# Batched attention followed by a top-2 mixture-of-experts feed-forward

A Trainium2 kernel in raw Bass, and a series of changes to it. Each change is traced through the code, then its result is given.

Each engine runs its own instruction stream over the same sequence of slots, with unrolled slots at both ends and a hardware loop over batch pairs between them. A slot works on several batches at once: statistics, query/key parts and row maxima for later batches, scores and exponentials for the current one, and normalisation, routing and scattering for earlier ones. After the slots, the vector engine builds the table `tab` of 128-row expert tiles, and the engines run T tiles of up projection, `Silu` gating and down projection with weights split into two parts. The PSUM buffers `misc`, `up`, `hTp` and `ob` are shared between stages. Counting semaphores order every hand-over, and the variable `reader` tells the tensor engine which count must be reached before `misc` may be overwritten.

## The inputs

The reference program's inputs, by name, type and shape:

~~~text
x: float32 [16, 128, 512]
ctx_2048: float32 [16, 128, 512]
itok_B_779_1933: int32 [16]
L0_ffn_gate_w: float32 [8, 512]
L0_ffn_w1: float32 [8, 1024, 512]
L0_ffn_w2: float32 [8, 512, 1024]
L0_ffn_w3: float32 [8, 1024, 512]
~~~

## The kernel

This version passes the check below. Parts that the changes do not touch are left out, as marked.

~~~python
from contextlib import ExitStack
import numpy as np
import concourse.bass as bass
from concourse import mybir
ALU = mybir.AluOpType
ACT = mybir.ActivationFunctionType
F32 = mybir.dt.float32
BF16 = mybir.dt.bfloat16
I32 = mybir.dt.int32
U32 = mybir.dt.uint32
AX_X = mybir.AxisListType.X
P = 128
LOOP_FIRST, LOOP_LAST = 2, 6
LEAD = 4
ENGINE_STEPS = {"prep": 14, "z": 4, "route_a": 6, "route_b": 5}
class Batch:
    def __init__(self, pair, parity, low, high):
        self.pair, self.parity = pair, parity
        self.low, self.high = low, high
    @property
    def n(self):
        return self.pair * 2 + self.parity
    def plus(self, k):
        p = self.parity + k
        return Batch(self.pair + p // 2, p % 2, self.low + k, self.high + k)
    def within(self, first, last):
        inside = first <= self.low and self.high <= last
        assert inside or self.high < first or self.low > last
        return inside
class Steps:
    def __init__(self, wait, sem, index, each):
        self.wait, self.sem, self.index, self.each, self.done = wait, sem, index, each, 0
    def step(self, instruction):
        self.done += 1
        instruction.then_inc(self.sem, 1)
        self.wait(self.sem, self.index * self.each + self.done)
    def end(self):
        assert self.done == self.each, (self.done, self.each)
def build(nc, x, ctx_kv, lengths, wpack, gate_t, out):
    B, HD, L = x.shape
    LK = ctx_kv.shape[2]
    H = 8
    DH = HD // H
    E, _, WLEN = wpack.shape
    D = L
    I = WLEN // (3 * D // P)
    KD, KI = D // P, I // P
    assert WLEN == KD * I * 2 + KI * D and HD == P and L == LK == 512
    SCALE = 1.0 / (64 ** 0.5 * float(np.log(20)))
    EPS = 1e-5
    TOK = B * P
    REG = TOK + P
    T = (2 * TOK + E * (P - 1)) // P
    CH = 1024
    NCH = WLEN // CH
    KROWS, MROW = 6 * DH, 6 * DH
    pd = nc.dram_tensor("parts_dram", [B, 2, P, 6, L], BF16, kind="Internal").ap()
    zs = nc.dram_tensor("slots_dram", [E * REG, D], F32, kind="Internal").ap()
    ys = nc.dram_tensor("expert_out_dram", [T * P, D], F32, kind="Internal").ap()
    sums_dram = nc.dram_tensor("sums_dram", [B, H, L], F32, kind="Internal").ap()
    recips_dram = nc.dram_tensor("recips_dram", [B, H, L], F32, kind="Internal").ap()
    maxima_dram = nc.dram_tensor("maxima_dram", [B, 2, H * L], BF16, kind="Internal").ap()
    with ExitStack() as cx:
        def sb(name, shape, dt):
            return cx.enter_context(nc.sbuf_tensor(name, shape, dt))
        def pb(name, shape, dt=F32):
            return cx.enter_context(nc.psum_tensor(name, shape, dt))
        def sem(name):
            return cx.enter_context(nc.semaphore(name))
        xres = sb("xres", [P, B, L], F32)
        W = sb("W", [P, 2 * 2 * WLEN], BF16)
# ... lines 72 to 81 left out
        U = sb("U", [P, 11264], F32)
# ... lines 83 to 111 left out
        psc = sb("psc", [P, 4], F32)
        zsc = sb("zsc", [P, 4], F32)
        gw = sb("gw", [P, KD, E], F32)
        sorted8 = sb("sorted8", [P, E], F32)
        order8 = sb("order8", [P, E], U32)
        masks = sb("masks", [P, 2, E], F32)
        place = sb("place", [P, 3, E], F32)
        maskb = sb("maskb", [P, E], BF16)
        mask_sum = sb("mask_sum", [P, E], BF16)
        ltri = sb("ltri", [P, P], BF16)
        onesb = sb("onesb", [P, P], BF16)
        idx = sb("idx", [P, 2, 2], I32)
        tio_i = sb("tio_i", [P, T], I32)
        tio = sb("tio", [P, 2, T], F32)
        upto = sb("upto", [P, E, E], F32)
        tab = sb("tab", [P, 3, T], I32)
        etab = sb("etab", [P, 2, E], I32)
        fidx = sb("fidx", [P, B, 2], I32)
        gexp = sb("gexp", [P, B], F32)
        gate = sb("gate", [P, 2, B], F32)
        small = U[:, 8192:9216]
        t3 = U[:, 7168:7168 + T * (E - 1)].rearrange("p (t e) -> p t e", e=E - 1)
        c3 = U[:, 7680:7680 + 2 * B * E].rearrange("p (n e) -> p n e", e=E)
        k3 = U[:, 7936:7936 + E * B].rearrange("p (e k) -> p e k", k=B)
        tiles, cum, tbase, base, delta, zero_rows, total = (small[:, n * E:(n + 1) * E] for n in range(7))
        expt, row_t = small[:, 128:128 + T], small[:, 192:192 + T]
        at_base = small[:, 256:256 + 2 * B]
        xrow = U[:, 0:1024].rearrange("p (b d) -> p b d", b=2)
# ... lines 140 to 158 left out
        S = {n: sem(n) for n in names}
# ... lines 160 to 166 left out
        def slots(engine, body):
            for b in range(-3, 2 * LOOP_FIRST):
                body(Batch(b // 2, b % 2, b, b))
            with engine.Fori(LOOP_FIRST, LOOP_LAST) as i:
                for par in range(2):
                    body(Batch(i, par, 2 * LOOP_FIRST + par, 2 * LOOP_LAST - 2 + par))
            for b in range(2 * LOOP_LAST, B + 2):
                body(Batch(b // 2, b % 2, b, b))
        N_CONST = 10
        block = cx.enter_context(nc.Block())
        @block.sync
        def _(sp):
            sp.dma_start(len_i[:, :], lengths.partition_broadcast(P)).then_inc(S["len_in"], 16)
            sp.dma_start(gw[:, :, :], gate_t.rearrange("(k p) e -> p k e", p=P)).then_inc(S["gate_in"], 16)
            def reload(b, half_h):
                heads = slice(4 * half_h, 4 * half_h + 4)
                for n, stacked in enumerate((qs, ks)):
                    sp.dma_start(stacked[0:KROWS, b.parity, heads, :],
                                 pd[bass.ds(b.n, 1), n, 4 * DH * half_h:4 * DH * (half_h + 1)].rearrange(
                                     "o (h d) c q -> (o d c) h q", h=4)).then_inc(st_in[b.parity][half_h], 16)
            def store_parts(b, n):
                dst = pd[bass.ds(b.n, 1), n].rearrange("o p c q -> (o p) c q")
                src = parts[:, b.parity]
                for first, count, part in ((0, 3, 0), (3, 2, 1), (5, 1, 2)):
                    values = src[:, 0:count, :] if n == 0 else \
                        src[:, 3 + part:4 + part, :].to_broadcast([P, count, L])
                    sp.dma_start(dst[:, first:first + count, :], values).then_inc(S["pd_out"], 16)
# ... lines 194 to 262 left out
            def load_tile(t, par):
                r = sp.value_load(tab[0:1, 0, bass.ds(t, 1)], min_val=0, max_val=E * REG - P)
                sp.dma_start(xrow[:, par, :], zs[bass.ds(r, P), :]).then_inc(xrow_in[par], 16)
            def store_tile(t, par):
                sp.wait_ge(S["yb_ready"], t + 1)
                sp.dma_start(ys[bass.ds(t * P, P), :], yb[:, par, :]).then_inc(y_out[par], 16)
            load_tile(0, 0)
            load_tile(1, 1)
            with sp.Fori(0, (T - 3) // 2) as i:
                for par in range(2):
                    sp.wait_ge(S["xt_ps"], i * 2 + par + 1)
                    load_tile(i * 2 + par + 2, par)
                    store_tile(i * 2 + par, par)
            sp.wait_ge(S["xt_ps"], T - 2)
            load_tile(T - 1, 0)
            store_tile(T - 3, 0)
# ... lines 279 to 286 left out
        def _(pool):
            g = nc.gpsimd
            def hold(semaphore, value):
                pool.wait_ge(semaphore, value)
                g.nop().then_inc(S["pool_held"], 1)
            k = S["setup"]
            g.memset(ident[:, :], 0.0).then_inc(k, 1)
            g.memset(selu[:, :, :], 0.0).then_inc(k, 1)
            g.memset(selb[:, :], 0.0).then_inc(k, 1)
            g.memset(ltri[:, :], 1.0).then_inc(k, 1)
            g.memset(vt, 0.0).then_inc(k, 1)
            hold(k, 5)
            c = S["consts"]
            g.affine_select(out=ident[:, :], in_=ident[:, :], compare_op=ALU.not_equal, fill=1.0, base=0,
                            pattern=[[-1, P]], channel_multiplier=1).then_inc(c, 1)
            for gr in range(2):
                v = selu[:, gr, :].rearrange("p (h d) -> p h d", h=H)
                g.affine_select(out=v, in_=v, compare_op=ALU.not_equal, fill=1.0, base=128 * gr,
                                pattern=[[-32, H], [-1, DH]], channel_multiplier=1).then_inc(c, 1)
            v = selb[:, :].rearrange("p (h d) -> p h d", h=H)
            g.affine_select(out=v, in_=v, compare_op=ALU.not_equal, fill=1.0, base=0,
                            pattern=[[-1, H], [0, DH]], channel_multiplier=1).then_inc(c, 1)
            g.affine_select(out=ltri[:, :], in_=ltri[:, :], compare_op=ALU.is_gt, fill=0.0, base=0,
                            pattern=[[1, P]], channel_multiplier=-1).then_inc(c, 1)
            g.memset(onesb[:, :], 1.0).then_inc(c, 1)
            g.memset(vt[:, :, :, :, DH:DH + 1], 1.0).then_inc(c, 1)
            g.memset(nm[:, :, :], 0.0).then_inc(c, 1)
            g.memset(mhalf[:, :], -0.5).then_inc(c, 1)
            g.memset(zero[:, :], 0.0).then_inc(c, 1)
            g.iota(tio_i[:, :], pattern=[[1, T]], base=0, channel_multiplier=0).then_inc(S["numbered"], 1)
            hold(c, N_CONST)
            def high_low(steps, dst_hi, dst_lo, src, tmp=None, moving=False):
                if moving:
                    steps.step(g.tensor_tensor(dst_hi, src, zero[:, :].to_broadcast(src.shape), ALU.add))
                else:
                    steps.step(g.tensor_scalar(dst_hi, src, 1.0, 0.0, ALU.mult, ALU.add))
                steps.step(g.tensor_tensor(tmp if tmp is not None else dst_lo, src, dst_hi, ALU.subtract))
            def split_chunk(dst_half, col, n, n_pair, par, moving=False):
                steps = Steps(hold, S["chunk_steps"], n, 2)
                hold(w_in[par], n_pair * 16 + 16)
                base = dst_half * half
                high_low(steps, W[:, bass.ds(col + base, CH)], W[:, bass.ds(col + (base + WLEN), CH)],
                         stage[:, par, :], moving=moving)
                steps.end()
            def slot(b):
                pbt = b.plus(2)
                if pbt.within(0, B - 1):
# ... lines 334 to 351 left out
                    st.end()
                    g.nop().then_inc(S["prep_done"], 1)
                if b.within(1, 1):
                    for n in range(2):
                        pool.dma_start(stage[:, n, :], wpack[0, :, n * CH:(n + 1) * CH]).then_inc(w_in[n], 16)
                if b.within(2, 1 + NCH):
# ... lines 358 to 362 left out
                    if b.within(1 + NCH, 1 + NCH):
                        g.nop().then_inc(S["w_ready"], 1)
                pv2 = b.plus(-2)
                if pv2.within(0, B - 1):
                    hold(S["idx_ready"], b.n - 1)
                    for a in range(2):
                        pool.indirect_dma_start(
                            out=zs[:, :], out_offset=bass.IndirectOffsetOnAxis(ap=idx[:, b.parity, a:a + 1], axis=0),
                            in_=z[:, b.parity, :], in_offset=None).then_inc(slots_out[b.parity], 16)
                pv = b.plus(-1)
                if pv.within(0, B - 1):
# ... lines 374 to 390 left out
            def expert(e, e_par, n0):
                for ch in range(2):
                    pool.dma_start(stage[:, ch, :], wpack[bass.ds(e, 1), :, ch * CH:(ch + 1) * CH].rearrange(
                        "o p c -> p (o c)")).then_inc(w_in[ch], 16)
                for ch in range(NCH):
                    split_chunk(e_par, ch * CH, n0 + ch, (n0 + ch - ch % 2) // 2 if isinstance(n0, int)
                                else e * (NCH // 2) + ch // 2, ch % 2)
                    if ch + 2 < NCH:
                        pool.dma_start(stage[:, ch % 2, :], wpack[bass.ds(e, 1), :, (ch + 2) * CH:(ch + 3) * CH]
                                       .rearrange("o p c -> p (o c)")).then_inc(w_in[ch % 2], 16)
                g.nop().then_inc(S["w_ready"], 1)
# ... lines 402 to 412 left out
            def gather(b, r):
                for a in range(2):
                    pool.indirect_dma_start(
                        out=gb[:, r, a, :], out_offset=None, in_=ys[:, :],
                        in_offset=bass.IndirectOffsetOnAxis(ap=fidx[:, b, a:a + 1], axis=0)) \
                        .then_inc(g_in[r], 16)
# ... lines 419 to 432 left out
                def exps(w, us_):
                    if not full:
                        return
                    for u in us_:
                        j, kk = u // 2, u % 2
                        if u == 0 and (w >= 2 or b.within(1, B - 1)):
                            act.wait_ge(S["pv_done"], b.n * 4 + (w - 1))
                        act.wait_ge(S["scores_ready"], b.n * 32 + (8 * w + u + 1))
                        s.activation(probs[:, w % 2, j, kk, :], sc[u % 2][:, :], ACT.Exp) \
                            .then_inc(S["exp_done"], 1)
                def take_out(bb, gr):
                    act.wait_ge(S["pv_done"], bb.n * 4 + 2 * gr + 2)
                    if bb.within(1, B - 1):
                        act.wait_ge(S["u_ready"], bb.n)
                        act.wait_ge(S["sums_out"], bb.n * 32)
                    s.activation(og[:, gr, :], ob[:, :], ACT.Copy).then_inc(S["og_ready"], 1)
# ... lines 449 to 481 left out
            def x_high(t, par):
                act.wait_ge(S["xt_ps"], t + 1)
                s.activation(xT[:, par, 0], misc[:, :].rearrange("p (k t) -> p k t", k=KD), ACT.Copy) \
                    .then_inc(S["xt_hi"], 1)
            def tile(t, par, first=False, last=False):
                if not first:
                    act.wait_ge(S["h_ready"], t * 2)
                for n in range(2):
                    act.wait_ge(S["up_ready"], t * 2 + n + 1)
                    s.activation(act_g[:, n * 512:(n + 1) * 512], up[n][0], ACT.Silu).then_inc(S["silu_done"], 1)
                if not last:
                    x_high(t + 1, 1 - par)
                act.wait_ge(S["ht_ps"], t + 1)
                for n in range(2):
                    s.activation(hT[:, par, 0, 4 * n:4 * n + 4, :], hTp[n][:, :].rearrange("p (k t) -> p k t", k=4),
                                 ACT.Copy).then_inc(S["ht_hi"], 1)
# ... lines 498 to 505 left out
        def _(dve):
# ... lines 507 to 518 left out
            st.end()
            def set_rows():
                v.memset(mask_sum[:, :], 0.0).then_inc(S["rows_set"], 1)
                v.memset(ks[96:128], 0.0).then_inc(S["rows_set"], 1)
                v.memset(qs[96:128], 0.0).then_inc(S["rows_set"], 1)
                dve.wait_ge(S["rows_set"], 3)
                v.memset(ks[96:98], 1.0).then_inc(S["rows_set"], 1)
                dve.wait_ge(S["rows_set"], 4)
            def slot(b):
                nb, pv, pv2, ahead2 = b.plus(1), b.plus(-1), b.plus(-2), b.plus(2)
                def maxima(ks_):
                    for i in ks_:
                        k = (i + LEAD) % 16
                        bb = nb if i + LEAD < 16 else ahead2
                        if not bb.within(0, B - 1):
                            continue
                        if k == 0 and bb.within(2, B - 1):
                            dve.wait_ge(S["mt_ready"], bb.n - 1)
                        dve.wait_ge(S["p1_ready"], bb.n * 16 + (k + 1))
                        v.tensor_reduce(nm[:, bb.parity, 2 * k:2 * k + 2],
                                        p1[k % 2][:, :].rearrange("p (c k) -> p c k", c=2), AX_X, ALU.max,
                                        negate=True).then_inc(S["p1_used"], 1)
                routes = pv2.within(0, B - 1)
                maxima(range(0, 2))
                if routes:
                    a_steps = Steps(dve.wait_ge, S["route_a_steps"], pv2.n, ENGINE_STEPS["route_a"])
                    dve.wait_ge(S["gate_ready"], b.n - 1)
                    two = experts2[:, bass.ds(pv2.n, 1), :].rearrange("p o a -> p (o a)")
                    v.nop().then_inc(S["dve_held"], 1)
                    a_steps.step(v.max(sorted8[:, :], misc[:, 0:E]))
                    v.nop().then_inc(S["dve_held"], 1)
                    a_steps.step(v.max_index(order8[:, :], sorted8[:, :], misc[:, 0:E]))
                    v.nop().then_inc(S["gate_used"], 1)
                maxima(range(2, 3))
                if routes:
# ... lines 554 to 559 left out
                    a_steps.end()
                    v.nop().then_inc(S["mask_ready"], 1)
                maxima(range(3, 7))
                if pv.within(0, B - 1):
                    dve.wait_ge(S["den_in"], b.n * 16)
                    if pv.within(1, B - 1):
                        dve.wait_ge(S["rec_out"], b.n * 16 - 16)
                    v.reciprocal(rden[:, :], den[:, :]).then_inc(S["rec_ready"], 1)
                if routes:
                    b_steps = Steps(dve.wait_ge, S["route_b_steps"], pv2.n, ENGINE_STEPS["route_b"])
                    dve.wait_ge(S["rank_ready"], b.n - 1)
                    b_steps.step(v.tensor_tensor(place[:, 2, :], misc[:, 0:E], first_rows[:, :], ALU.add))
                    v.nop().then_inc(S["rank_used"], 1)
                    b_steps.step(v.tensor_tensor(mask_sum[:, :], mask_sum[:, :], maskb[:, :], ALU.add))
                    b_steps.step(v.tensor_tensor(place[:, 0:2, :], masks[:, :, :],
                                                 place[:, 2, :].unsqueeze(1).to_broadcast([P, 2, E]), ALU.mult))
                if routes:
                    row = rows[:, bass.ds(pv2.n, 1), :].rearrange("p o a -> p (o a)")
                    b_steps.step(v.tensor_reduce(row, place[:, 0:2, :], AX_X, ALU.add))
                    if b.within(4, B + 1):
                        dve.wait_ge(slots_out[pv2.parity], pv2.pair * 32)
                    v.nop().then_inc(S["dve_held"], 1)
                    b_steps.step(v.tensor_copy(idx[:, b.parity, :], row))
                    b_steps.end()
                    v.nop().then_inc(S["idx_ready"], 1)
                maxima(range(7, 10))
                lb = b.plus(3)
                if lb.within(0, B - 1):
                    dve.wait_ge(loads[lb.parity], lb.pair * 32 + 32)
                    if lb.within(2, B - 1):
                        dve.wait_ge(S["prep_done"], b.n + 2)
                    if lb.within(1, B - 1):
                        dve.wait_ge(S["st1_ready"], b.n + 3)
                    v.bn_stats(st1[:, :], xres[:, bass.ds(lb.n, 1), :].rearrange("p o q -> p (o q)")) \
                        .then_inc(S["st1_steps"], 1)
                    dve.wait_ge(S["st1_steps"], b.n + 4)
                    v.nop().then_inc(S["dve_held"], 1)
                    v.bn_aggr(mv1[:, lb.parity, :], st1[:, :]).then_inc(S["st1_ready"], 1)
                if b.within(-2, -2):
                    set_rows()
                maxima(range(10, 12))
                if pv.within(0, B - 1):
                    dve.wait_ge(S["r_ready"], b.n)
                    dve.wait_ge(S["us_ready"], b.n)
                    if pv.within(1, B - 1):
                        dve.wait_ge(S["x1_ready"], b.n - 1)
                    v.tensor_tensor(tb[:, :], misc[:, :], us[:, :], ALU.mult).then_inc(S["t_ready"], 1)
                if nb.within(0, B - 1):
                    dve.wait_ge(S["mt_ready"], b.n + 2)
                    if nb.within(1, B - 1):
                        dve.wait_ge(S["m_out"], b.n * 16 + 16)
                    v.tensor_copy(mrow[:, 0, :], misc[0:32, 0:P]).then_inc(S["m_steps"], 1)
                    dve.wait_ge(S["m_steps"], b.n + 2)
                    v.tensor_tensor(mrow[:, 1, :], misc[0:32, 0:P], mrow[:, 0, :], ALU.subtract) \
                        .then_inc(S["m_ready"], 1)
                maxima(range(12, 14))
                if pv.within(0, B - 1):
                    dve.wait_ge(S["x1_ready"], b.n)
                    if pv.within(1, B - 1):
                        dve.wait_ge(S["st2_ready"], b.n - 1)
# ... lines 620 to 622 left out
                    if pv.within(1, B - 1):
                        dve.wait_ge(S["z_ready"], b.n - 1)
                    v.nop().then_inc(S["dve_held"], 1)
                    v.bn_aggr(mv2[:, :], st2[:, :]).then_inc(S["st2_ready"], 1)
                maxima(range(14, 16))
# ... lines 628 to 631 left out
            link(v.tensor_tensor(gexp[:, :].unsqueeze(2), scores2[:, :, 1:2], scores2[:, :, 0:1], ALU.subtract))
            v.nop().then_inc(S["routed"], 1)
            link(v.memset(cv[:, :], 0.0))
            link(v.tensor_tensor(c3, numbers[:, :].unsqueeze(1).to_broadcast([P, 2 * B, E]),
                                 experts2[:, :, :].rearrange("p b a -> p (b a)").unsqueeze(2).to_broadcast([P, 2 * B, E]), ALU.is_equal))
            dve.wait_ge(S["cnt_ready"], 1)
            cnt = misc[:, 0:E]
            link(v.tensor_tensor(zero_rows, cnt, first_rows[:, :], ALU.add))
            link(v.tensor_copy(etab[:, 0, :], zero_rows))
            v.nop().then_inc(S["zero_ready"], 1)
            link(v.tensor_tensor(k3, cnt.unsqueeze(2).to_broadcast([P, E, B]),
                                 tio[:, 1, 0:B].unsqueeze(1).to_broadcast([P, E, B]), ALU.is_gt))
            link(v.tensor_reduce(tiles, k3, AX_X, ALU.add))
            link(v.tensor_tensor(upto[:, :, :], upto[:, :, :], tiles.unsqueeze(1).to_broadcast([P, E, E]), ALU.mult))
            link(v.tensor_reduce(cum, upto[:, :, :], AX_X, ALU.add))
            link(v.tensor_scalar(etab[:, 1, :], cum, 1.0, None, ALU.add))
            link(v.tensor_tensor(t3, tio[:, 0, :].unsqueeze(2).to_broadcast([P, T, E - 1]),
                                 cum[:, 0:E - 1].unsqueeze(1).to_broadcast([P, T, E - 1]), ALU.is_ge))
            link(v.tensor_reduce(expt, t3, AX_X, ALU.add))
            link(v.tensor_scalar(tab[:, 2, :], expt, 1.0, None, ALU.add))
            link(v.tensor_copy(tab[:, 1, :], expt))
            link(v.tensor_scalar(tab[:, 1, :], tab[:, 1, :], 1, None, ALU.bitwise_and))
            link(v.tensor_scalar(delta, tiles, -float(P), float(REG), ALU.mult, ALU.add))
            link(v.tensor_tensor(t3, t3, delta[:, 0:E - 1].unsqueeze(1).to_broadcast([P, T, E - 1]), ALU.mult))
            link(v.tensor_reduce(row_t, t3, AX_X, ALU.add))
            link(v.tensor_tensor(row_t, row_t, tio[:, 1, :], ALU.add))
            link(v.tensor_scalar(tab[:, 0, :], row_t, zero_rows[:, E - 1:E], None, ALU.min))
            v.nop().then_inc(S["tab_ready"], 1)
            link(v.tensor_tensor(tbase, cum, tiles, ALU.subtract))
            link(v.scalar_tensor_tensor(base, tbase, -float(P), first_rows[:, :], ALU.mult, ALU.add))
            link(v.tensor_tensor(c3, c3, base.unsqueeze(1).to_broadcast([P, 2 * B, E]), ALU.mult))
            link(v.tensor_reduce(at_base, c3, AX_X, ALU.add))
            link(v.tensor_tensor(fidx[:, :, :], rows[:, :, :], at_base.rearrange("p (b a) -> p b a", a=2), ALU.subtract))
            dve.wait_ge(S["gexp_ready"], 1)
            link(v.tensor_scalar(gate[:, 1, :], gexp[:, :], 1.0, None, ALU.add))
            link(v.reciprocal(gate[:, 0, :], gate[:, 1, :]))
            link(v.tensor_tensor(gate[:, 1, :], gexp[:, :], gate[:, 0, :], ALU.mult))
            def x_low(t, par):
                dve.wait_ge(S["xt_hi"], t + 1)
                v.tensor_tensor(xT[:, par, 1], misc[:, :].rearrange("p (k t) -> p k t", k=KD), xT[:, par, 0],
                                ALU.subtract).then_inc(S["xt_lo"], 1)
            def take_y(t, par, early=False):
                dve.wait_ge(S["tiles_done"], t + 2)
                if not early:
                    dve.wait_ge(y_out[par], (t - par) * 8)
                v.tensor_copy(yb[:, par, :], ob[:, :]).then_inc(S["yb_ready"], 1)
            def tile(t, par, first=False, last=False, early=False):
                if not first:
                    dve.wait_ge(S["ht_ps"], t)
                for n in range(2):
                    dve.wait_ge(S["silu_done"], t * 2 + n + 1)
                    v.tensor_tensor(hbuf[:, n * 512:(n + 1) * 512], up[n][1], act_g[:, n * 512:(n + 1) * 512],
                                    ALU.mult).then_inc(S["h_ready"], 1)
                if not last:
                    x_low(t + 1, 1 - par)
                if not first:
                    take_y(t - 1, 1 - par, early)
                for n in range(2):
                    dve.wait_ge(S["ht_hi"], t * 2 + n + 1)
                    v.tensor_tensor(hT[:, par, 1, 4 * n:4 * n + 4, :], hTp[n][:, :].rearrange("p (k t) -> p k t", k=4),
                                    hT[:, par, 0, 4 * n:4 * n + 4, :], ALU.subtract).then_inc(S["ht_lo"], 1)
            x_low(0, 0)
            tile(0, 0, first=True)
# ... lines 695 to 701 left out
            take_y(T - 1, 0)
            v.nop().then_inc(S["comb_steps"], 1)
            with dve.Fori(0, B // 4) as i:
                for r in range(4):
# ... lines 706 to 714 left out
        def _(pe):
# ... lines 716 to 718 left out
            pe.wait_ge(S["gate_in"], 16)
            def slot(b):
                nb, pv, pv2 = b.plus(1), b.plus(-1), b.plus(-2)
                full, ahead = b.within(0, B - 1), nb.within(0, B - 1)
                behind = pv.within(0, B - 1)
                def rows_unit(i):
                    k = (i + LEAD) % 16
                    bb = nb if i + LEAD < 16 else b.plus(2)
                    if not bb.within(0, B - 1):
                        return
                    hh, qh = k // 2, k % 2
                    if k % 8 == 0:
                        pe.wait_ge(st_in[bb.parity][k // 8], bb.pair * 32 + 32)
                    if k >= 2 or bb.within(1, B - 1):
                        pe.wait_ge(S["p1_used"], bb.n * 16 + (k - 1))
                    for c in range(2):
                        q0 = (2 * qh + c) * P
                        ins = m.matmul(p1[k % 2][:, c * 512:(c + 1) * 512], qs[0:KROWS, bb.parity, hh, q0:q0 + P],
                                       ks[0:KROWS, bb.parity, hh, :], start=True, stop=True)
                    ins.then_inc(S["p1_ready"], 1)
                def score(w, u):
                    j, kk = u // 2, u % 2
                    h, kc = 4 * (w // 2) + j, 2 * (w % 2) + kk
                    if w == 0 and u == 0:
                        pe.wait_ge(S["m_in"], b.n * 16 + 16)
                    if w or u >= 2 or b.within(1, B - 1):
                        pe.wait_ge(S["exp_done"], b.n * 32 + (8 * w + u - 1))
                    m.matmul(sc[u % 2][:, :], ks[:, b.parity, h, kc * P:(kc + 1) * P], qs[:, b.parity, h, :],
                             start=True, stop=True).then_inc(S["scores_ready"], 1)
                def values(bb, w, kk):
                    if kk == 0:
                        pe.wait_ge(S["exp_done"], bb.n * 32 + 8 * (w + 1))
                        if w == 0:
                            pe.wait_ge(S["vt_ready"], bb.n + 1)
                        if w == 2 or (w == 0 and bb.within(1, B - 1)):
                            pe.wait_ge(S["og_ready"], bb.n * 2 + w // 2)
                    kc = 2 * (w % 2) + kk
                    for j in range(4):
# ... lines 757 to 762 left out
                for w in range(4):
                    for u in range(8):
# ... lines 765 to 768 left out
                        if (w, u) == (0, 3) and pv2.within(0, B - 1):
                            pe.wait_ge(*reader)
                            for k in range(KD):
                                ins = m.matmul(misc[:, 0:E], zt[:, k, :], gw[:, k, :], start=(k == 0),
# ... lines 773 to 781 left out
                        if (w, u) == (0, 7) and ahead:
                            pe.wait_ge(S["cv_in"], b.n * 16 + 32)
                            if reader:
                                pe.wait_ge(*reader)
                            for kc in range(4):
                                ins = m.transpose(misc[:, kc * P:(kc + 1) * P], cv[:, kc * P:(kc + 1) * P], ident[:, :])
                            ins.then_inc(S["vt_ps"], 1)
                            reader = (S["vt_ready"], b.n + 2)
                        if (w, u) == (1, 2) and behind:
                            if reader:
                                pe.wait_ge(*reader)
                            pe.wait_ge(S["og_ready"], b.n * 2)
                            for gr in range(2):
                                ins = m.matmul(misc[:, :], selu[:, gr, :], og[:, gr, :], start=(gr == 0), stop=(gr == 1))
                            ins.then_inc(S["u_ready"], 1)
                            reader = (S["us_ready"], b.n)
                        if (w, u) == (1, 4) and pv2.within(0, B - 1):
                            pe.wait_ge(*reader)
                            pe.wait_ge(S["mask_ready"], b.n - 1)
                            m.matmul(misc[:, 0:E], ltri[:, :], maskb[:, :], start=True, stop=False)
                            m.matmul(misc[:, 0:E], onesb[:, :], mask_sum[:, :], start=False, stop=True) \
                                .then_inc(S["rank_ready"], 1)
                            reader = (S["rank_used"], b.n - 1)
                        if (w, u) == (2, 7) and behind:
                            pe.wait_ge(S["rec_in"], b.n * 16)
                            if reader:
                                pe.wait_ge(*reader)
                            m.matmul(misc[:, :], selb[:, :], r8[:, :], start=True, stop=True).then_inc(S["r_ready"], 1)
                            reader = (S["t_ready"], b.n)
                        if (w, u) == (3, 0) and ahead:
                            pe.wait_ge(S["p1_used"], b.n * 16 + 32)
                            if reader:
                                pe.wait_ge(*reader)
                            m.transpose(misc[:, 0:P], nm[:, nb.parity, :], ident[:, :]).then_inc(S["mt_ready"], 1)
                            reader = (S["m_ready"], b.n + 2)
                        if (w, u) == (3, 6) and behind:
                            pe.wait_ge(S["z_ready"], b.n)
                            pe.wait_ge(*reader)
                            for k in range(KD):
                                ins = m.transpose(misc[:, k * P:(k + 1) * P], z[:, pv.parity, k * P:(k + 1) * P],
                                                  ident[:, :])
                            ins.then_inc(S["zt_ps"], 1)
            slots(pe, slot)
            pe.wait_ge(S["og_ready"], 2 * B)
            m.nop().then_inc(S["attn_done"], 1)
            pe.wait_ge(S["rank_used"], B)
            pe.wait_ge(S["route_b_steps"], ENGINE_STEPS["route_b"] * B)
            m.matmul(misc[:, 0:E], onesb[:, :], mask_sum[:, :], start=True, stop=True).then_inc(S["cnt_ready"], 1)
            pe.wait_ge(S["tab_ready"], 1)
            m.nop().then_inc(S["tiles_done"], 1)
            def x_tile(t, par, first=False):
                pe.wait_ge(xrow_in[par], (t - par) * 8 + 16)
                if not first:
                    pe.wait_ge(S["xt_lo"], t)
                for k in range(KD):
                    ins = m.transpose(misc[:, k * P:(k + 1) * P], xrow[:, par, k * P:(k + 1) * P], ident[:, :])
                ins.then_inc(S["xt_ps"], 1)
            def split_products(bank, stat, w_off, n_chunks, stride, col):
                for k in range(n_chunks):
                    for n, (s_part, w_part) in enumerate(((0, 0), (0, 1), (1, 0))):
                        at_w = w_off + (w_part * WLEN + col + k * stride)
                        ins = m.matmul(bank, stat[:, s_part, k, :], W[:, bass.ds(at_w, 512)],
                                       start=(k == 0 and n == 0), stop=(k == n_chunks - 1 and n == 2))
                return ins
            def half_of(t):
                e = pe.value_load(tab[0:1, 1, bass.ds(t, 1)], min_val=0, max_val=1)
                return e * half
            def up_tile(t, par, first=False):
                ready = pe.value_load(tab[0:1, 2, bass.ds(t, 1)], min_val=1, max_val=E)
                off = half_of(t)
                pe.wait_ge(S["w_ready"], ready)
                pe.wait_ge(S["xt_lo"], t + 1)
                for n in range(2):
                    if not first:
                        pe.wait_ge(S["h_ready"], t * 2 - 1 + n)
                    for wn in range(2):
                        ins = split_products(up[n][wn], xT[:, par], off, KD, I, wn * KD * I + n * 512)
                    ins.then_inc(S["up_ready"], 1)
            def down_tile(t, par, first=False):
                off = half_of(t)
                pe.wait_ge(S["ht_lo"], t * 2 + 2)
                if not first:
                    pe.wait_ge(S["yb_ready"], t)
                ins = split_products(ob[:, :], hT[:, par], off, KI, D, 2 * KD * I)
                ins.then_inc(S["tiles_done"], 1)
            def h_tile(t, par, first=False):
                pe.wait_ge(S["h_ready"], t * 2 + 2)
                if not first:
                    pe.wait_ge(S["ht_lo"], t * 2)
                for k in range(KI):
                    ins = m.transpose(hTp[k // 4][:, (k % 4) * P:(k % 4 + 1) * P], hbuf[:, k * P:(k + 1) * P], ident[:, :])
                ins.then_inc(S["ht_ps"], 1)
            def tile(t, par, last=False, second=False):
                up_tile(t, par)
                if not last:
                    x_tile(t + 1, 1 - par)
                down_tile(t - 1, 1 - par, first=second)
                h_tile(t, par)
            x_tile(0, 0, first=True)
            up_tile(0, 0, first=True)
            x_tile(1, 1)
            h_tile(0, 0, first=True)
            tile(1, 1, second=True)
            tile(2, 0)
            with pe.Fori(1, (T - 3) // 2) as i:
                tile(i * 2 + 1, 1)
                tile(i * 2 + 2, 0)
            tile(T - 2, 1)
            tile(T - 1, 0, last=True)
            down_tile(T - 1, 0)
def kernel(x, ctx_2048, itok_B_779_1933, L0_ffn_gate_w, L0_ffn_w1, L0_ffn_w2, L0_ffn_w3):
    import concourse.bacc as _bacc
    from concourse.bass_utils import run_bass_kernel_spmd as _run
    def chunked(w):
        w = np.asarray(w)
        e, o, i = w.shape
        return w.transpose(0, 2, 1).reshape(e, i // P, P, o).transpose(0, 2, 1, 3).reshape(e, P, i // P * o)
    arrays = {
        "x_dram": np.ascontiguousarray(x),
        "ctx_dram": np.ascontiguousarray(ctx_2048),
        "lengths_dram": np.ascontiguousarray(itok_B_779_1933),
        "wpack_dram": np.ascontiguousarray(np.concatenate(
            [chunked(L0_ffn_w1), chunked(L0_ffn_w3), chunked(L0_ffn_w2)], axis=2)),
        "gate_dram": np.ascontiguousarray(np.asarray(L0_ffn_gate_w).T),
    }
    nc = _bacc.Bacc("TRN2", target_bir_lowering=False, num_devices=1)
    args = [nc.dram_tensor(n, a.shape, mybir.dt.from_np(a.dtype), kind="ExternalInput").ap() for n, a in arrays.items()]
    out = nc.dram_tensor("out_dram", arrays["x_dram"].shape, F32, kind="ExternalOutput").ap()
    build(nc, *args, out)
    r = _run(nc, [arrays], core_ids=[0])
    return r.results[0]["out_dram"]
~~~

## The check

Each version is built for the chip and then run in the instruction-level simulator with its race detector on. The run must end, and the outputs must be finite and agree with the reference within bounds. A version can fail by a data race (a PSUM bank conflict among them), a semaphore race, a deadlock, NaN or inf, wrong values, a read of memory that it has not written, or a refusal by the build. The simulator fills memory that was never written with NaN and refuses most reads of bytes that still belong to an earlier tile.

## Change 1, to the kernel above

~~~diff
--- before.py
+++ after.py
@@ -728,7 +728,7 @@
                         return
                     hh, qh = k // 2, k % 2
                     if k % 8 == 0:
-                        pe.wait_ge(st_in[bb.parity][k // 8], bb.pair * 32 + 32)
+                        pe.wait_ge(st_in[bb.parity][k // 8], bb.pair * 192 + 192)
                     if k >= 2 or bb.within(1, B - 1):
                         pe.wait_ge(S["p1_used"], bb.n * 16 + (k - 1))
                     for c in range(2):
@@ -802,18 +802,17 @@
                             m.matmul(misc[:, 0:E], onesb[:, :], mask_sum[:, :], start=False, stop=True) \
                                 .then_inc(S["rank_ready"], 1)
                             reader = (S["rank_used"], b.n - 1)
-                        if (w, u) == (2, 7) and behind:
-                            pe.wait_ge(S["rec_in"], b.n * 16)
-                            if reader:
-                                pe.wait_ge(*reader)
-                            m.matmul(misc[:, :], selb[:, :], r8[:, :], start=True, stop=True).then_inc(S["r_ready"], 1)
-                            reader = (S["t_ready"], b.n)
-                        if (w, u) == (3, 0) and ahead:
+                        if (w, u) == (2, 6) and ahead:
                             pe.wait_ge(S["p1_used"], b.n * 16 + 32)
                             if reader:
                                 pe.wait_ge(*reader)
                             m.transpose(misc[:, 0:P], nm[:, nb.parity, :], ident[:, :]).then_inc(S["mt_ready"], 1)
                             reader = (S["m_ready"], b.n + 2)
+                        if (w, u) == (3, 0) and behind:
+                            pe.wait_ge(S["rec_in"], b.n * 16)
+                            pe.wait_ge(*reader)
+                            m.matmul(misc[:, :], selb[:, :], r8[:, :], start=True, stop=True).then_inc(S["r_ready"], 1)
+                            reader = (S["t_ready"], b.n)
                         if (w, u) == (3, 6) and behind:
                             pe.wait_ge(S["z_ready"], b.n)
                             pe.wait_ge(*reader)
~~~

The change raises the `st_in` threshold in `rows_unit` from 32 to 192 per pair, and moves the `nm` transpose on the tensor engine ahead of the `r8` matmul. Two things are to be checked: whether the increments made by `reload` bring `st_in` to `bb.pair * 192 + 192`, and whether the new order of `mt_ready` and `r_ready` agrees with the order in which the vector engine waits for them.

`reload` issues two transfers per batch and half, one for `qs` and one for `ks`, each adding 16, so `st_in[parity][half]` gains 32 per batch of its parity. In slot -2, `i` = 12 gives `k` = 0 and batch 0, and the tensor engine waits for 0 * 192 + 192 = 192. Batch 0 supplies 32; 192 takes batches 0, 2, 4, 6, 8 and 10.

In the same slot the vector engine stands in `maxima(range(12, 14))`, waiting for `p1_ready` 1, which only the matmul behind that `st_in` wait raises. Batch 2's statistics come from `lb = b.plus(3)` in slot -1, which the vector engine cannot enter. Its `mv1` is never written, its rows are never prepared, and its reload never follows. The circle is closed.

The new order holds a second circle. In slot 1 the `r8` matmul waits for `m_ready` 3, while the vector engine waits for `r_ready` 1 before it raises `m_ready` to 3. Slot -2 comes first, so the kernel stops there.

Verdict: it deadlocks.

Result: the version deadlocked.

~~~text
DeadlockException: Deadlock detected!
simulate(): machine quiescent with 64 timeline(s) still parked — deadlock:
  core 0 I-10953: parked on DeviceAcquire { device: Engine { engine: Activation, component: WAIT_STAGE }, role: OTHER, parts: DeviceParts { mask: 65535, mode: 0 } }
  core 0 I-2781: parked on SemWait { wait: SyncWait { sync_type: semaphore, id: 128, ant_name: Some("vt_ps"), wait_mode: sem_ge_imm, wait_value: Some(1), wait_reg: None }, receive_overhead_ns: 8 }
  core 0 I-2783: parked on DeviceAcquire { device: Engine { engine: Activation, component: WAIT_STAGE }, role: OTHER, parts: DeviceParts { mask: 65535, mode: 0 } }
  core 0 I-2785: parked on DeviceAcquire { device: Engine { engine: Activation, component: WAIT_STAGE }, role: OTHER, parts: DeviceParts { mask: 65535, mode: 0 } }
[cut]
~~~

## Change 2, to the kernel above

~~~diff
--- before.py
+++ after.py
@@ -51,6 +51,7 @@
     TOK = B * P
     REG = TOK + P
     T = (2 * TOK + E * (P - 1)) // P
+    SURE = 2 * TOK // P
     CH = 1024
     NCH = WLEN // CH
     KROWS, MROW = 6 * DH, 6 * DH
@@ -121,10 +122,10 @@
         ltri = sb("ltri", [P, P], BF16)
         onesb = sb("onesb", [P, P], BF16)
         idx = sb("idx", [P, 2, 2], I32)
-        tio_i = sb("tio_i", [P, T], I32)
-        tio = sb("tio", [P, 2, T], F32)
+        tio_i = sb("tio_i", [P, T + 1], I32)
+        tio = sb("tio", [P, 2, T + 1], F32)
         upto = sb("upto", [P, E, E], F32)
-        tab = sb("tab", [P, 3, T], I32)
+        tab = sb("tab", [P, 4, T + 1], I32)
         etab = sb("etab", [P, 2, E], I32)
         fidx = sb("fidx", [P, B, 2], I32)
         gexp = sb("gexp", [P, B], F32)
@@ -313,7 +314,7 @@
             g.memset(nm[:, :, :], 0.0).then_inc(c, 1)
             g.memset(mhalf[:, :], -0.5).then_inc(c, 1)
             g.memset(zero[:, :], 0.0).then_inc(c, 1)
-            g.iota(tio_i[:, :], pattern=[[1, T]], base=0, channel_multiplier=0).then_inc(S["numbered"], 1)
+            g.iota(tio_i[:, :], pattern=[[1, T + 1]], base=0, channel_multiplier=0).then_inc(S["numbered"], 1)
             hold(c, N_CONST)
             def high_low(steps, dst_hi, dst_lo, src, tmp=None, moving=False):
                 if moving:
@@ -645,17 +646,18 @@
             link(v.tensor_tensor(upto[:, :, :], upto[:, :, :], tiles.unsqueeze(1).to_broadcast([P, E, E]), ALU.mult))
             link(v.tensor_reduce(cum, upto[:, :, :], AX_X, ALU.add))
             link(v.tensor_scalar(etab[:, 1, :], cum, 1.0, None, ALU.add))
-            link(v.tensor_tensor(t3, tio[:, 0, :].unsqueeze(2).to_broadcast([P, T, E - 1]),
+            link(v.tensor_tensor(t3, tio[:, 0, 0:T].unsqueeze(2).to_broadcast([P, T, E - 1]),
                                  cum[:, 0:E - 1].unsqueeze(1).to_broadcast([P, T, E - 1]), ALU.is_ge))
             link(v.tensor_reduce(expt, t3, AX_X, ALU.add))
-            link(v.tensor_scalar(tab[:, 2, :], expt, 1.0, None, ALU.add))
-            link(v.tensor_copy(tab[:, 1, :], expt))
-            link(v.tensor_scalar(tab[:, 1, :], tab[:, 1, :], 1, None, ALU.bitwise_and))
+            link(v.tensor_scalar(tab[:, 2, 0:T], expt, 1.0, None, ALU.add))
+            link(v.tensor_copy(tab[:, 1, 0:T], expt))
+            link(v.tensor_scalar(tab[:, 1, 0:T], tab[:, 1, 0:T], 1, None, ALU.bitwise_and))
             link(v.tensor_scalar(delta, tiles, -float(P), float(REG), ALU.mult, ALU.add))
             link(v.tensor_tensor(t3, t3, delta[:, 0:E - 1].unsqueeze(1).to_broadcast([P, T, E - 1]), ALU.mult))
             link(v.tensor_reduce(row_t, t3, AX_X, ALU.add))
-            link(v.tensor_tensor(row_t, row_t, tio[:, 1, :], ALU.add))
-            link(v.tensor_scalar(tab[:, 0, :], row_t, zero_rows[:, E - 1:E], None, ALU.min))
+            link(v.tensor_tensor(row_t, row_t, tio[:, 1, 0:T], ALU.add))
+            link(v.tensor_scalar(tab[:, 0, 0:T], row_t, zero_rows[:, E - 1:E], None, ALU.min))
+            link(v.tensor_scalar(tab[:, 3, :], tio[:, 0, :], cum[:, E - 1:E], None, ALU.is_le))
             v.nop().then_inc(S["tab_ready"], 1)
             link(v.tensor_tensor(tbase, cum, tiles, ALU.subtract))
             link(v.scalar_tensor_tensor(base, tbase, -float(P), first_rows[:, :], ALU.mult, ALU.add))
@@ -877,18 +879,44 @@
                     x_tile(t + 1, 1 - par)
                 down_tile(t - 1, 1 - par, first=second)
                 h_tile(t, par)
+            def maybe_tile(t, par, last=False):
+                needed = pe.value_load(tab[0:1, 3, bass.ds(t, 1)], min_val=0, max_val=1)
+                with pe.If(needed > 0):
+                    tile(t, par, last)
+                with pe.Else():
+                    pe.wait_ge(S["xt_lo"], t + 1)
+                    pe.wait_ge(S["h_ready"], t * 2)
+                    for n in range(2):
+                        m.nop().then_inc(S["up_ready"], 1)
+                    if not last:
+                        pe.wait_ge(xrow_in[1 - par], (t + 1 - (1 - par)) * 8 + 16)
+                        m.nop().then_inc(S["xt_ps"], 1)
+                    pe.wait_ge(S["ht_lo"], t * 2)
+                    pe.wait_ge(S["yb_ready"], t - 1)
+                    m.nop().then_inc(S["tiles_done"], 1)
+                    pe.wait_ge(S["h_ready"], t * 2 + 2)
+                    m.nop().then_inc(S["ht_ps"], 1)
             x_tile(0, 0, first=True)
             up_tile(0, 0, first=True)
             x_tile(1, 1)
             h_tile(0, 0, first=True)
             tile(1, 1, second=True)
             tile(2, 0)
-            with pe.Fori(1, (T - 3) // 2) as i:
+            with pe.Fori(1, SURE // 2) as i:
                 tile(i * 2 + 1, 1)
                 tile(i * 2 + 2, 0)
-            tile(T - 2, 1)
-            tile(T - 1, 0, last=True)
-            down_tile(T - 1, 0)
+            with pe.Fori(SURE // 2, (T - 3) // 2) as i:
+                maybe_tile(i * 2 + 1, 1)
+                maybe_tile(i * 2 + 2, 0)
+            maybe_tile(T - 2, 1)
+            maybe_tile(T - 1, 0, last=True)
+            needed = pe.value_load(tab[0:1, 3, T:T + 1], min_val=0, max_val=1)
+            with pe.If(needed > 0):
+                down_tile(T - 1, 0)
+            with pe.Else():
+                pe.wait_ge(S["ht_lo"], 2 * T)
+                pe.wait_ge(S["yb_ready"], T - 1)
+                m.nop().then_inc(S["tiles_done"], 1)
 def kernel(x, ctx_2048, itok_B_779_1933, L0_ffn_gate_w, L0_ffn_w1, L0_ffn_w2, L0_ffn_w3):
     import concourse.bacc as _bacc
     from concourse.bass_utils import run_bass_kernel_spmd as _run
~~~

The change adds a flag row to `tab` and lets the tensor engine replace unneeded expert tiles past `SURE` with waits and increments. Two things are to be checked: whether `tab[:, 3, :]` is 1 for every `t` at which `tile` or the final `down_tile` has real work, and whether the `Else` branches give each semaphore the same count as `tile`, with increments ordered after the accesses they release.

`tab[:, 3, :]` holds `t <= cum[E - 1]`, and the last `cum` is the total N of 128-row tiles. `tile(t)` works on tile t but calls `down_tile(t - 1)`, so it has real work up to t = N, where the flag is still 1. The final `down_tile(T - 1)` reads column T, which is 1 only for N = T. Rounding up per expert gives N >= 2 * TOK / P = `SURE`, and the unconditional loop ends at tile `SURE`. The row is written before `tab_ready`.

`Else` adds 2 to `up_ready` and 1 each to `xt_ps` (unless last), `tiles_done` and `ht_ps`, as `tile` does. The Trainium skill's PSUM page says that a nop's increment does not wait for earlier matmuls to complete, so the waits must. `h_ready` 2t, `xt_lo` t + 1, `yb_ready` t - 1 and `ht_lo` 2t each show that the vector engine has finished reading `up`, `misc`, `ob` or `hTp`, after the matmul that filled it. Stale results go only to `ys` tiles from N on, which `fidx` never addresses.

Verdict: it passes the check.

Result: the version passed the check.

## Change 3, on top of change 2

~~~diff
--- before.py
+++ after.py
@@ -884,8 +884,8 @@
                 with pe.If(needed > 0):
                     tile(t, par, last)
                 with pe.Else():
-                    pe.wait_ge(S["xt_lo"], t + 1)
-                    pe.wait_ge(S["h_ready"], t * 2)
+                    pe.wait_ge(S["ht_ps"], t)
+                    pe.wait_ge(S["tiles_done"], t)
                     for n in range(2):
                         m.nop().then_inc(S["up_ready"], 1)
                     if not last:
@@ -914,8 +914,7 @@
             with pe.If(needed > 0):
                 down_tile(T - 1, 0)
             with pe.Else():
-                pe.wait_ge(S["ht_lo"], 2 * T)
-                pe.wait_ge(S["yb_ready"], T - 1)
+                pe.wait_ge(S["tiles_done"], T)
                 m.nop().then_inc(S["tiles_done"], 1)
 def kernel(x, ctx_2048, itok_B_779_1933, L0_ffn_gate_w, L0_ffn_w1, L0_ffn_w2, L0_ffn_w3):
     import concourse.bacc as _bacc
~~~

The change replaces the opening waits of the skipped-tile branch with waits on `ht_ps` and `tiles_done`, and the final branch's waits with one on `tiles_done`. Two things are to be checked: whether `up_ready` and `xt_ps` may rise without the waits on `h_ready` and `xt_lo`, and whether the last `tiles_done` increment is safe without waits on `ht_lo` and `yb_ready`.

Before tile t the tensor engine has raised `ht_ps` t times, and `tiles_done` t times: the starting nop plus one for each down tile 0 to t - 2, real or skipped. The new waits therefore need only its own earlier work, and they hold until real matmuls have completed. `h_ready` 2t was already awaited by `h_tile(t - 1)`, or the previous `Else`, as `t * 2 + 2`; the scalar engine also awaits it before `Silu`. For `xt_ps`, the kept `xrow_in` wait needs `load_tile(t + 1)`, which the sync engine issues after `store_tile(t - 2)` has waited for `yb_ready` t - 1. `take_y(t - 2)` raises that count behind `x_low(t)` on the vector queue, a strict FIFO by the Trainium skill's PSUM page. So `x_low(t)` has read `misc` before `x_high(t + 1)` does.

In the final branch, `tiles_done` T is the starting nop plus T - 1 down tiles, so `ob` holds a closed group. The removed waits guarded a read of `hT` and an overwrite of `ob`; this branch does neither. `take_y(T - 1, 0)` guards `yb` with its own `y_out` wait.

Verdict: it passes the check.

Result: the version passed the check.
